# A change to a kernel

A Trainium2 kernel in raw Bass. Each change is traced through the code before it is run; then its result is given, and at the end why.

## The inputs

The reference program's inputs, by name, type and shape:

~~~text
x: float32 [2, 1024, 256]
ctx_1024: float32 [2, 77, 256]
mask_1x1xSxS2_bk1: bool [1, 1, 1024, 77]
L0_attn_attention_mask: int32 [4, 1024]
L0_attn_Wk: float32 [256, 256]
L0_attn_bk: float32 [256]
L0_attn_Wka: float32 [256, 256]
L0_attn_bka: float32 [256]
L0_attn_Wv: float32 [256, 256]
L0_attn_bv: float32 [256]
L0_attn_gamma: float32 [256]
L0_attn_beta: float32 [256]
L0_xattn_W_q: float32 [256, 256]
L0_xattn_W_k: float32 [256, 256]
L0_xattn_W_v: float32 [256, 256]
L0_xattn_W_o: float32 [256, 256]
L0_ffn_router_w: float32 [8, 256]
L0_ffn_router_b: float32 [8]
L0_ffn_w1: float32 [8, 1024, 256]
L0_ffn_b1: float32 [8, 1024]
L0_ffn_w2: float32 [8, 256, 1024]
L0_ffn_b2: float32 [8, 256]
L0_ffn_ln_w: float32 [256]
L0_ffn_ln_b: float32 [256]
~~~

## The kernel

This version passes the check below. Parts that the changes do not touch are left out, as marked.

~~~python
from contextlib import ExitStack
import concourse.bass as bass
from concourse import mybir
F32 = mybir.dt.float32
BF16 = mybir.dt.bfloat16
I32 = mybir.dt.int32
U32 = mybir.dt.uint32
U8 = mybir.dt.uint8
ALU = mybir.AluOpType
ACT = mybir.ActivationFunctionType
AX = mybir.AxisListType
P = 128
B, S, D = 2, 1024, 256
T = B * S
KD = D // P
TILES = T // P
CT = 4
CHUNK = CT * P
CPB = S // CHUNK
CHUNKS = T // CHUNK
SC = 77
HEADS, DK = 16, 16
HC = P // DK
HG = 4
VW = DK + 1
E, FF = 8, 1024
KF = FF // P
TOPK = 2
SLOT_TILES = TOPK * T // P + E - 1
XS_TILES = SLOT_TILES + 1
EPS = 1e-5
EPS_FFN = 1e-12
MASKED = -1e30
QUADS = HEADS // 4
STEPS = CT * QUADS
RING = 4
CARRIES = 2 * CHUNKS + 1
GROUPS = TILES // CT
def decoder_layer(nc, x, ctxT, maskT, wk, bk, wka, bka, wv, bv, gamma, beta, wq, wxk, wxv, wo,
                  rw, rb, w1, b1, w2, b2, lnw, lnb, out):
    xs = nc.dram_tensor("sorted_tokens", [XS_TILES * P, D], F32).ap()
    ys = nc.dram_tensor("sorted_outputs", [SLOT_TILES * P, D], F32).ap()
    x_rows = x.rearrange("(t p) d -> p t d", p=P)
    out_rows = out.rearrange("(t p) d -> p t d", p=P)
    xs_tiles = xs.rearrange("(t p) d -> p t d", p=P)
    ys_tiles = ys.rearrange("(t p) d -> p t d", p=P)
    with ExitStack() as ctx:
        def sb(name, shape, dt=F32):
            return ctx.enter_context(nc.sbuf_tensor(name, shape, dt))
        def sem(name):
            return ctx.enter_context(nc.semaphore(name))
        W1 = sb("expert_w1", [P, E * KD * FF])
        W2 = sb("expert_w2", [P, E * KF * D])
        LATE = sb("front_weights_then_b1", [P, E * FF])
        X2 = sb("x2", [P, TILES, D])
        R = sb("work", [P, 5888])
        w1_v = W1[:, :].rearrange("p (e k f) -> p e k f", e=E, k=KD)
        w2_v = W2[:, :].rearrange("p (e k n) -> p e k n", e=E, k=KF)
        EW = KD * FF
        EARLY = 5
        def slot(n):
            t, m = (W1, n) if n < 6 else (W2, n - 6)
            return t[:, EARLY * EW + m * 1024:EARLY * EW + (m + 1) * 1024]
        def by_tile(ap):
            return ap.rearrange("p (j d) -> p j d", j=CT)
        def by_chunk(ap):
            return ap.rearrange("p (k n) -> p k n", k=KD)
# ... lines 68 to 77 left out
        r2 = by_tile(slot(8))
        x1 = by_tile(slot(9))
        x2c = by_tile(slot(10))
        qT = by_chunk(slot(11))
        off = [0]
        def late(n):
            off[0] += n
            return LATE[:, off[0] - n:off[0]]
        def late_w():
            return late(KD * D).rearrange("p (k n) -> p k n", k=KD)
# ... lines 88 to 91 left out
        rw_s = late(KD * E).rearrange("p (k e) -> p k e", k=KD)
        rb_s = late(E)
# ... lines 94 to 99 left out
        x2T = by_chunk(R[:, 4304:5328])
# ... lines 101 to 128 left out
        LN1, LN2, LN3 = norms
# ... lines 130 to 136 left out
        logits = sb("logits", [P, TILES, E])
# ... lines 138 to 141 left out
        def tmp(*shape):
            n = 1
            for m in shape:
                n *= m
            at[0] += n
            assert at[0] <= 3840
            v = R[:, at[0] - n:at[0]]
            if len(shape) == 2:
                v = v.rearrange("p (a b) -> p a b", a=shape[0])
            return v
# ... lines 152 to 154 left out
        both = tmp(TILES, E)
# ... lines 156 to 171 left out
        pa = ctx.enter_context(nc.psum_tensor("psum_a", [P, KD, 512], F32))
        pb = ctx.enter_context(nc.psum_tensor("psum_b", [P, KD, 512], F32))
        pc = ctx.enter_context(nc.psum_tensor("psum_c", [P, KD, 512], F32))
        pv = ctx.enter_context(nc.psum_tensor("psum_v", [P, 512], F32))
        pm = ctx.enter_context(nc.psum_tensor("psum_m", [P, 512], F32))
# ... lines 177 to 199 left out
        def _(sp):
# ... lines 201 to 208 left out
            for dst, src in ((wxk_s, wxk), (wxv_s, wxv), (wq_s, wq), (wo_s, wo)):
                sp.dma_start(dst, src.rearrange("(k p) n -> p k n", p=P)).then_inc(ctx_in, 16)
            sp.dma_start(rw_s, rw.rearrange("(k p) e -> p k e", p=P)).then_inc(ctx_in, 16)
            sp.dma_start(rb_s, rb.partition_broadcast(P)).then_inc(ctx_in, 16)
            sp.wait_ge(zero_made, 1)
            sp.dma_start(xs_tiles, zero_t.rearrange("p (a d) -> p a d", a=1).to_broadcast([P, XS_TILES, D])).then_inc(pads_zeroed, 16)
            for e in range(EARLY):
                sp.dma_start(w1_v[:, e], w1[e].rearrange("(k p) f -> p k f", p=P)).then_inc(experts_in, 16)
                sp.dma_start(w2_v[:, e], w2[e].rearrange("(k p) d -> p k d", p=P)).then_inc(experts_in, 16)
            with sp.Fori(0, CHUNKS - 1) as it:
                sp.wait_ge(x_free, it + 1)
                sp.dma_start(xc, x_rows[:, bass.ds(it * CT + CT, CT), :]).then_inc(x_in, 16)
            sp.wait_ge(lg_ready, CHUNKS)
            sp.wait_ge(x2_kept, CHUNKS)
            for e in range(EARLY, E):
                sp.dma_start(w1_v[:, e], w1[e].rearrange("(k p) f -> p k f", p=P)).then_inc(experts_in, 16)
# ... lines 225 to 232 left out
            with sp.Fori(1, SLOT_TILES) as t:
                sp.wait_ge(xt_mm, t + 1)
                sp.dma_start(xt, xs_tiles[:, bass.ds(t + 1, 1), :]).then_inc(xt_in, 16)
                sp.wait_ge(y_ready, t)
                sp.dma_start(ys_tiles[:, bass.ds(t - 1, 1), :], yt).then_inc(y_out, 16)
            sp.wait_ge(y_ready, SLOT_TILES)
            sp.dma_start(ys_tiles[:, SLOT_TILES - 1, :], yt).then_inc(y_out, 16)
# ... lines 240 to 247 left out
        def _(pool):
# ... lines 249 to 258 left out
                               pattern=[[0, HG], [-1, SC]], channel_multiplier=1).then_inc(made, 1)
            pool.affine_select(out=hmask, in_=hmask, compare_op=ALU.is_ge, fill=0.0, base=0,
                               pattern=[[-DK, HC]], channel_multiplier=1).then_inc(made, 1)
            pool.wait_ge(made, 8)
            pool.affine_select(out=hmask, in_=hmask, compare_op=ALU.is_ge, fill=0.0, base=DK - 1,
                               pattern=[[DK, HC]], channel_multiplier=-1).then_inc(made, 1)
            def rsqrt(norm, count):
                pool.wait_ge(norm["var_ready"], count)
                pool.tensor_tensor(norm["rstd"][:, :], norm["veps"][:, :], mhalf[:, :], ALU.pow).then_inc(norm["rstd_ready"], 1)
            def self_attention(n):
                rsqrt(LN1, n + 1)
                pool.wait_ge(key_sum, n + 1)
                pool.tensor_tensor(kexp, kexp, keysT, ALU.mult).then_inc(kk_ready, 1)
                rsqrt(LN2, n + 1)
                pool.wait_ge(x1_ready, n + 1)
                pool.tensor_copy(X2[:, bass.ds(n * CT, CT), :], x1).then_inc(x1_kept, 1)
            def cross_attention(it):
                rsqrt(LN3, it + 1)
                pool.wait_ge(x2_ready, it + 1)
                pool.tensor_copy(X2[:, bass.ds(it * CT, CT), :], x2c).then_inc(x2_kept, 1)
            pool.wait_ge(pads_zeroed, 16)
            self_attention(0)
            with pool.Fori(0, CHUNKS - 1) as it:
                self_attention(it + 1)
                cross_attention(it)
            cross_attention(CHUNKS - 1)
            pool.wait_ge(lg_ready, CHUNKS)
            pool.iota(tau, pattern=[[1, XS_TILES], [0, E]], base=0, channel_multiplier=0,
                      allow_small_or_imprecise_dtypes=True).then_inc(route_consts, 1)
            pool.iota(rev, pattern=[[-1, E]], base=E, channel_multiplier=0,
                      allow_small_or_imprecise_dtypes=True).then_inc(route_consts, 1)
            pool.memset(ones_m, 1.0).then_inc(route_consts, 1)
            pool.memset(ones_r, 1.0).then_inc(route_consts, 1)
            pool.wait_ge(route_consts, 4)
            pool.affine_select(out=tri, in_=ones_m, compare_op=ALU.is_gt, fill=0.0, base=0,
# ... lines 294 to 296 left out
            for t in range(TILES):
                for c in range(TOPK):
                    pool.indirect_dma_start(xs, bass.IndirectOffsetOnAxis(where[c][:, t:t + 1], 0), X2[:, t, :],
                                            None).then_inc(scattered, 16)
            pool.wait_ge(y_out, 16 * SLOT_TILES)
            def gather(g):
                for t in range(g * CT, g * CT + CT):
                    for c in range(TOPK):
                        pool.indirect_dma_start(y_of[c][:, t, :], None, ys,
                                                bass.IndirectOffsetOnAxis(where[c][:, t:t + 1], 0)).then_inc(gathered[t], 16)
            for g in range(GROUPS + 2):
                if g < GROUPS:
# ... lines 309 to 314 left out
        def _(act):
            act.wait_ge(consts_in, 5 * 16)
            act.mul(bka_s[:, :], bka_s[:, :], D ** -0.5).then_inc(bka_ready, 1)
            act.wait_ge(bka_ready, 1)
            def normalised(n):
                act.wait_ge(hT_mm, n + 1)
                for k in range(KD):
                    last = act.activation(hT[:, k, :], pb[:, k, :], ACT.Identity, scale=gam[:, k:k + 1],
                                          bias=bet[:, k:k + 1])
                last.then_inc(hT_ready, 1)
            def keys(n):
                act.wait_ge(k_mm, n + 1)
                for k in range(KD):
                    last = act.activation(keysT[:, k, :], pb[:, k, :], ACT.Identity, bias=bk_s[:, k:k + 1])
                last.then_inc(kT_ready, 1)
            def key_weights(n):
                act.wait_ge(ka_mm, n + 1)
                for k in range(KD):
                    last = act.activation(kexp[:, k, :], pb[:, k, :], ACT.Exp, scale=D ** -0.5, bias=bka_s[:, k:k + 1])
                last.then_inc(kexp_ready, 1)
            def x1_features(n):
                act.wait_ge(x1T_mm, n + 1)
                act.activation(x1T, pb[:, :, :], ACT.Copy).then_inc(x1T_ready, 1)
            def queries(n):
                act.wait_ge(q_mm, n + 1)
                act.activation(qT, pb[:, :, :], ACT.Copy).then_inc(qT_ready, 1)
            def cross_attention(it, nxt):
                def turned_probs(h):
                    act.wait_ge(pT_mm, it * STEPS + h + 1)
                    act.activation(probT[0:SC, h % RING], pc[0:SC, h % 2, :].rearrange("p (h q) -> p h q", h=HG),
                                   ACT.Copy).then_inc(pT_ready, 1)
                def turned_heads(j):
                    act.wait_ge(mT_mm, it * CT + j + 1)
                    act.activation(mergedT[:, j % 2], pm[:, 0:D].rearrange("p (k q) -> p k q", k=KD),
                                   ACT.Copy).then_inc(mT_ready, 1)
                for h in range(STEPS):
                    act.wait_ge(sub_ready, it * STEPS + h + 1)
                    act.activation(prob[:, h % RING], prob[:, h % RING], ACT.Exp, scale=DK ** -0.5).then_inc(exp_ready, 1)
                    if h >= 1:
                        turned_probs(h - 1)
                    if h >= QUADS and h % QUADS == 1:
                        turned_heads(h // QUADS - 1)
                    if nxt is not None:
                        if h == 1:
                            normalised(nxt)
                        if h == 2:
                            keys(nxt)
                        if h == 3:
                            key_weights(nxt)
                        if h == AT_X1T + 1:
                            x1_features(nxt)
                turned_probs(STEPS - 1)
                turned_heads(CT - 1)
                if nxt is not None:
                    queries(nxt)
                act.wait_ge(x2T_mm, it + 1)
                act.activation(x2T, pa[:, :, :], ACT.Copy).then_inc(x2T_ready, 1)
            for stage in (normalised, keys, key_weights, x1_features, queries):
                stage(0)
            with act.Fori(0, CHUNKS - 1) as it:
                cross_attention(it, it + 1)
            cross_attention(CHUNKS - 1, None)
            act.wait_ge(route, ROUTE_DIFF)
            act.activation(ex, ex, ACT.Exp).then_inc(ex_ready, 1)
            with act.Fori(0, SLOT_TILES) as t:
                for n in range(2):
                    act.wait_ge(hb_ready, t * 2 + n + 1)
                    act.activation(hg[:, n * 512:(n + 1) * 512], hb[:, n * 512:(n + 1) * 512],
                                   ACT.Gelu).then_inc(hg_ready, 1)
                act.wait_ge(hgT_mm, t * 2 + 1)
                act.activation(hgT[:, 0:KF // 2, :], pb[:, 0, :].rearrange("p (k q) -> p k q", k=KF // 2),
                               ACT.Copy).then_inc(hgT_ready, 1)
        @block.vector
        def _(dve):
            def moments(norm, src, eps, count):
                stats = norm["stats"]
                for j in range(CT):
                    last = dve.bn_stats(stats[:, j, :], src[:, j, :])
                last.then_inc(norm["stats_done"], 1)
                mean_e, mean_o, var_e, var_o = stats[:, :, 1], stats[:, :, 4], stats[:, :, 2], stats[:, :, 5]
                dve.wait_ge(norm["stats_done"], count)
                dve.tensor_tensor(norm["mdiff"][:, :], mean_e, mean_o, ALU.subtract)
                dve.tensor_tensor(norm["msum"][:, :], mean_e, mean_o, ALU.add)
                dve.scalar_tensor_tensor(norm["vsum"][:, :], var_e, D * eps, var_o, ALU.add,
                                         ALU.add).then_inc(norm["moments_done"], 1)
                dve.wait_ge(norm["moments_done"], 2 * count - 1)
                dve.scalar_tensor_tensor(norm["msq"][:, :], norm["mdiff"][:, :], 0.25, norm["mdiff"][:, :], ALU.mult, ALU.mult)
                dve.tensor_scalar(norm["mean"][:, :], norm["msum"][:, :], 0.5, None, ALU.mult).then_inc(norm["moments_done"], 1)
                dve.wait_ge(norm["moments_done"], 2 * count)
                dve.scalar_tensor_tensor(norm["veps"][:, :], norm["vsum"][:, :], 1.0 / D, norm["msq"][:, :], ALU.mult,
                                         ALU.add).then_inc(norm["var_ready"], 1)
            def normalise(norm, src, dst, count, done):
                dve.wait_ge(norm["rstd_ready"], count)
                for j in range(CT):
                    last = dve.tensor_scalar(dst[:, j, :], src[:, j, :], norm["mean"][:, j:j + 1], norm["rstd"][:, j:j + 1],
                                             ALU.subtract, ALU.mult)
                last.then_inc(done, 1)
            dve.wait_ge(ctx_in, 8 * 16)
            dve.tensor_scalar(mask_b[0:SC, :], mask_raw, MASKED, None, ALU.mult).then_inc(mask_made, 1)
            dve.memset(vaug[0:SC], 1.0).then_inc(mask_made, 1)
            dve.wait_ge(made, MADE)
# ... lines 416 to 428 left out
            def kept_in(n):
                return bass.ds(n + 1 + (n % CPB) * CHUNKS, 1)
            def input_moments(n):
                dve.wait_ge(x_in, n * 16 + 16)
                moments(LN1, xc, EPS, n + 1)
            def input_normalise(n):
                normalise(LN1, xc, h0, n + 1, h0_ready)
            def sum_weights(n):
                dve.tensor_copy(start[:, :, :], carry[:, bass.ds(n, 1)].rearrange("p a s k -> p (a s) k")).then_inc(started, 1)
                dve.wait_ge(kexp_ready, n + 1)
                dve.wait_ge(started, n + 1)
                for k in range(KD):
                    last = dve.tensor_tensor_scan(csum[:, k, :], one_s, kexp[:, k, :], start[:, 0, k:k + 1], ALU.mult, ALU.add)
                last.then_inc(key_sum, 1)
                dve.wait_ge(key_sum, n + 1)
            def invert(n, part):
                cols = slice(part % 2 * CHUNK // 2, (part % 2 + 1) * CHUNK // 2)
                dve.reciprocal(kw[:, part // 2, cols], csum[:, part // 2, cols]).then_inc(recip_ready, 1)
            def weigh_keys(n):
                dve.wait_ge(recip_ready, n * 4 + 4)
                dve.wait_ge(kk_ready, n + 1)
                dve.tensor_tensor(kw, kw, kexp, ALU.mult).then_inc(kw_ready, 1)
            def pool_keys(n):
                dve.wait_ge(kw_ready, n + 1)
                for k in range(KD):
                    last = dve.tensor_tensor_scan(pooled[:, k, :], one_s, kw[:, k, :], start[:, 1, k:k + 1], ALU.mult, ALU.add)
                last.then_inc(pooled_ready, 1)
                dve.wait_ge(pooled_ready, n + 1)
                dve.tensor_copy(carry[:, kept_in(n), 0].rearrange("p a k -> p (a k)"), csum[:, :, CHUNK - 1])
                dve.tensor_copy(carry[:, kept_in(n), 1].rearrange("p a k -> p (a k)"), pooled[:, :, CHUNK - 1])
            def times_values(n):
                dve.wait_ge(v_mm, n + 1)
                for k in range(KD):
                    last = dve.scalar_tensor_tensor(attnT[:, k, :], pb[:, k, :], bv_s[:, k:k + 1], pooled[:, k, :],
                                                    ALU.add, ALU.mult)
                last.then_inc(attn_ready, 1)
            def x1_moments(n):
                dve.wait_ge(at_mm, n + 1)
                dve.tensor_tensor(h0, pb_t, xc, ALU.add).then_inc(x_free, 1)
                dve.wait_ge(x_free, n + 1)
                moments(LN2, h0, EPS, n + 1)
            def x1_normalise(n):
                normalise(LN2, h0, x1, n + 1, x1_ready)
            def cross_attention(it, nxt):
                def residual(j):
                    dve.wait_ge(x1_kept, it + 1)
                    dve.wait_ge(o_mm, it * CT + j + 1)
                    dve.tensor_tensor(r2[:, j, :], pm[:, D:2 * D], X2[:, bass.ds(it * CT + j, 1), :].rearrange("p a d -> p (a d)"),
                                      ALU.add).then_inc(r2_ready, 1)
                def normalise_heads(j):
                    dve.wait_ge(pv_mm, it * CT + j + 1)
                    sums = pv[:, 0:HEADS * VW].rearrange("p (h v) -> p h v", h=HEADS)
                    dve.reciprocal(psum_r[:, :], sums[:, :, DK]).then_inc(rec_ready, 1)
                    dve.wait_ge(rec_ready, it * CT + j + 1)
                    dve.scalar_tensor_tensor(pscale[:, :], smax[:, j % 2, :], MASKED / 10, psum_r[:, :], ALU.is_gt,
                                             ALU.mult).then_inc(scale_ready, 1)
                    dve.wait_ge(scale_ready, it * CT + j + 1)
                    dve.tensor_tensor(merged[:, j % 2, :].rearrange("p (h v) -> p h v", h=HEADS), sums[:, :, 0:DK],
                                      pscale[:, :].rearrange("p (h v) -> p h v", v=1).to_broadcast([P, HEADS, DK]),
                                      ALU.mult).then_inc(merged_ready, 1)
                for h in range(STEPS):
                    j, quad = divmod(h, QUADS)
                    scores = pa[:, h % 2, 0:HG * SC].rearrange("p (h k) -> p h k", h=HG)
                    top = smax[:, j % 2, quad * HG:(quad + 1) * HG]
                    dve.wait_ge(s_mm, it * STEPS + h + 1)
                    dve.tensor_reduce(top, scores, AX.X, ALU.max).then_inc(max_ready, 1)
                    dve.wait_ge(max_ready, it * STEPS + h + 1)
                    dve.tensor_tensor(prob[:, h % RING], scores,
                                      top.rearrange("p (h k) -> p h k", k=1).to_broadcast([P, HG, SC]),
                                      ALU.subtract).then_inc(sub_ready, 1)
                    if h >= QUADS and quad == 0:
                        normalise_heads(j - 1)
                    if h >= QUADS and quad == QUADS - 1:
                        residual(j - 1)
                    if nxt is not None:
                        if h == 0:
                            input_moments(nxt)
                            input_normalise(nxt)
                        if h == 4:
                            sum_weights(nxt)
                        if h in (5, 6):
                            invert(nxt, 2 * (h - 5))
                            invert(nxt, 2 * (h - 5) + 1)
                        if h == 7:
                            weigh_keys(nxt)
                            pool_keys(nxt)
                        if h == AT_TURN:
                            times_values(nxt)
                        if h == AT_TURN + 1:
                            x1_moments(nxt)
                        if h == AT_TURN + 2:
                            x1_normalise(nxt)
                normalise_heads(CT - 1)
                residual(CT - 1)
                dve.wait_ge(r2_ready, it * CT + CT)
                moments(LN3, r2, EPS, it + 1)
                normalise(LN3, r2, x2c, it + 1, x2_ready)
                dve.wait_ge(lg_mm, it + 1)
                dve.wait_ge(x2_kept, it + 1)
                dve.tensor_tensor(logits[:, bass.ds(it * CT, CT), :], pm[:, 0:CT * E].rearrange("p (j e) -> p j e", j=CT),
                                  rb_s.rearrange("p (j e) -> p j e", j=1).to_broadcast([P, CT, E]),
                                  ALU.add).then_inc(lg_ready, 1)
            input_moments(0)
            input_normalise(0)
            sum_weights(0)
            for part in range(4):
                invert(0, part)
            for stage in (weigh_keys, pool_keys, times_values, x1_moments, x1_normalise):
                stage(0)
            with dve.Fori(0, CHUNKS - 1) as it:
                cross_attention(it, it + 1)
            cross_attention(CHUNKS - 1, None)
            steps = [0]
            def then(ins):
                steps[0] += 1
                ins.then_inc(route, 1)
                dve.wait_ge(route, steps[0])
            def per_e(ap):
                return ap.rearrange("p (a e) -> p a e", a=1).to_broadcast([P, TILES, E])
            def per_t(ap):
                return ap.rearrange("p (t e) -> p t e", e=1).to_broadcast([P, TILES, E])
            dve.wait_ge(lg_ready, CHUNKS)
            dve.wait_ge(route_consts, 5)
            lg = logits[:, :, :]
            for c, (src, top) in enumerate(((lg, m1), (rest, m2))):
                then(dve.tensor_reduce(top, src, AX.X, ALU.max))
# ... lines 555 to 558 left out
                if c == 0:
                    then(dve.scalar_tensor_tensor(rest, hot[0], -3e38, lg, ALU.mult, ALU.add))
            then(dve.tensor_tensor(both, hot[0], hot[1], ALU.add))
            assert steps[0] == ROUTE_BOTH
            then(dve.tensor_tensor(ex, m2, m1, ALU.subtract))
# ... lines 564 to 588 left out
            then(dve.tensor_reduce(tilef, tge, AX.X, ALU.add))
            dve.tensor_scalar(expert_of[:, :], tilef, float(E - 1), None, ALU.min).then_inc(table_ready, 1)
            dve.wait_ge(table_ready, 1)
            dve.wait_ge(ex_ready, 1)
# ... lines 593 to 597 left out
            def copy_xtT(n):
                dve.wait_ge(xt_mm, n)
                dve.tensor_copy(xtT, pm[:, 0:D].rearrange("p (k q) -> p k q", k=KD)).then_inc(xt_ready, 1)
            def hidden(t, e):
                for n in range(2):
                    dve.wait_ge(h_mm, t * 2 + n + 1)
                    dve.tensor_tensor(hb[:, n * 512:(n + 1) * 512], pa[:, n, :],
                                      b1_s[:, bass.ds(e, 1), n * 512:(n + 1) * 512].rearrange("p a f -> p (a f)"),
                                      ALU.add).then_inc(hb_ready, 1)
                copy_xtT(t + 2)
            def copy_hgT(t):
                dve.wait_ge(hgT_mm, t * 2 + 2)
                dve.tensor_copy(hgT[:, KF // 2:KF, :],
                                pb[:, 1, :].rearrange("p (k q) -> p k q", k=KF // 2)).then_inc(hgT_ready, 1)
            def finish_tile(n, e):
                dve.wait_ge(y_mm, n)
                dve.tensor_tensor(yt, pv[:, 0:D], b2_s[:, bass.ds(e, 1), :].rearrange("p a d -> p (a d)"),
                                  ALU.add).then_inc(y_ready, 1)
            def expert(t):
                return nc.values_load(expert_of[0:1, bass.ds(t, 1)], engines=[mybir.EngineType.DVE], min_val=0, max_val=E - 1,
                                      skip_runtime_bounds_check_because="the table is clamped to the experts")
# ... lines 619 to 630 left out
            def step(ins):
                fs[0] += 1
                ins.then_inc(fin_step, 1)
                dve.wait_ge(fin_step, fs[0])
# ... lines 635 to 647 left out
            def scale_and_add(g):
                dve.wait_ge(LN1["rstd_ready"], CHUNKS + g + 1)
                for j in range(CT):
                    last = dve.scalar_tensor_tensor(zed[:, j, :], acc[g % 2][:, j, :], LN1["mean"][:, j:j + 1], lnw_s,
                                                    ALU.subtract, ALU.mult)
                step(dve.tensor_tensor(fin[:, g * CT:(g + 1) * CT, :], X2[:, g * CT:(g + 1) * CT, :],
                                       lnb_s.rearrange("p (j d) -> p j d", j=1).to_broadcast([P, CT, D]), ALU.add))
                for j in range(CT):
                    last = dve.scalar_tensor_tensor(fin[:, g * CT + j, :], zed[:, j, :], LN1["rstd"][:, j:j + 1],
                                                    fin[:, g * CT + j, :], ALU.mult, ALU.add)
                step(last)
                moments(LN2, fin[:, g * CT:(g + 1) * CT, :], EPS, CHUNKS + g + 1)
            def finish(g):
                rows = fin[:, g * CT:(g + 1) * CT, :]
                normalise(LN2, rows, rows, CHUNKS + g + 1, fin_ready)
# ... lines 663 to 669 left out
        def _(pe):
# ... lines 671 to 683 left out
            def project(dst, w, src):
                for c in range(KD):
                    for k in range(KD):
                        last = pe.matmul(dst[:, c, :], w[:, k, c * P:(c + 1) * P], src[:, k, :], start=(k == 0),
                                         stop=(k == KD - 1))
                return last
            def to_features(dst, src):
                for j in range(CT):
                    for k in range(KD):
                        last = pe.transpose(dst[:, k, j * P:(j + 1) * P], src[:, j, k * P:(k + 1) * P], ident[:, :])
                return last
            def normalised(n):
                pe.wait_ge(h0_ready, n + 1)
                to_features(pb, h0).then_inc(hT_mm, 1)
            def keys(n):
                pe.wait_ge(hT_ready, n + 1)
                project(pb, wk_s, hT).then_inc(k_mm, 1)
            def key_weights(n):
                pe.wait_ge(kT_ready, n + 1)
                project(pb, wka_s, keysT).then_inc(ka_mm, 1)
            def values(n):
                pe.wait_ge(kexp_ready, n + 1)
                project(pb, wv_s, hT).then_inc(v_mm, 1)
            def turn_attention(n):
                pe.wait_ge(attn_ready, n + 1)
                for j in range(CT):
                    for k in range(KD):
                        last = pe.transpose(pb_t[:, j, k * P:(k + 1) * P], attnT[:, k, j * P:(j + 1) * P], ident[:, :])
                last.then_inc(at_mm, 1)
            def x1_features(n):
                pe.wait_ge(x1_ready, n + 1)
                to_features(pb, x1).then_inc(x1T_mm, 1)
            def queries(n):
                pe.wait_ge(x1T_ready, n + 1)
                project(pb, wq_s, x1T).then_inc(q_mm, 1)
            def cross_attention(it, nxt):
                b = it // CPB
                def scores(h):
                    j, quad = divmod(h, QUADS)
                    half, g = divmod(quad, HC // HG)
                    if h >= 2:
                        pe.wait_ge(sub_ready, it * STEPS + h - 1)
                    dst = pa[:, h % 2, 0:HG * SC]
                    pe.matmul(dst, qT[:, half, j * P:(j + 1) * P],
                              kbd[:, bass.ds(b, 1), half, g * HG:(g + 1) * HG, :].rearrange("p a h k -> p (a h k)"),
                              start=True, stop=False)
                    pe.matmul(dst, mask_b[0:SC, bass.ds((it % CPB) * CHUNK + j * P, P)],
                              eye4[0:SC, :, :].rearrange("p h k -> p (h k)"), start=False, stop=True).then_inc(s_mm, 1)
                def turn_probs(h):
                    pe.wait_ge(exp_ready, it * STEPS + h + 1)
                    if h >= 2:
                        pe.wait_ge(pT_ready, it * STEPS + h - 1)
                    for n in range(HG):
                        last = pe.transpose(pc[0:SC, h % 2, n * P:(n + 1) * P], prob[:, h % RING, n, :], ident[:, :])
                    last.then_inc(pT_mm, 1)
                def weigh_values(h):
                    j, quad = divmod(h, QUADS)
                    pe.wait_ge(pT_ready, it * STEPS + h + 1)
                    if quad == 0 and j >= 1:
                        pe.wait_ge(merged_ready, it * CT + j)
                    for n in range(HG):
                        head = quad * HG + n
                        last = pe.matmul(pv[:, head * VW:(head + 1) * VW], probT[0:SC, h % RING, n, :],
                                         vaug[0:SC, bass.ds(b, 1), head, :].rearrange("p a v -> p (a v)"),
                                         start=True, stop=True)
                    if quad == QUADS - 1:
                        last.then_inc(pv_mm, 1)
                def turn_heads(j):
                    pe.wait_ge(merged_ready, it * CT + j + 1)
                    for k in range(KD):
                        last = pe.transpose(pm[:, k * P:(k + 1) * P], merged[:, j % 2, k * P:(k + 1) * P], ident[:, :])
                    last.then_inc(mT_mm, 1)
                def project_out(j):
                    pe.wait_ge(mT_ready, it * CT + j + 1)
                    if j >= 1:
                        pe.wait_ge(r2_ready, it * CT + j)
                    for k in range(KD):
                        last = pe.matmul(pm[:, D:2 * D], mergedT[:, j % 2, k, :], wo_s[:, k, :], start=(k == 0),
                                         stop=(k == KD - 1))
                    last.then_inc(o_mm, 1)
# ... lines 764 to 767 left out
                for h in range(STEPS):
                    if h + 2 < STEPS:
                        scores(h + 2)
                    if h + 1 < STEPS:
                        turn_probs(h + 1)
                    weigh_values(h)
                    if h >= QUADS and h % QUADS == 0:
                        turn_heads(h // QUADS - 1)
                    if h >= QUADS and h % QUADS == 1:
                        project_out(h // QUADS - 1)
                    if nxt is not None:
                        if h == 0:
                            normalised(nxt)
                        if h == 1:
                            keys(nxt)
                        if h == 2:
                            key_weights(nxt)
                        if h == 4:
                            values(nxt)
                        if h == AT_TURN:
                            turn_attention(nxt)
                        if h == AT_X1T:
                            x1_features(nxt)
                turn_heads(CT - 1)
                if nxt is not None:
                    queries(nxt)
                project_out(CT - 1)
                pe.wait_ge(x2_ready, it + 1)
                to_features(pa, x2c).then_inc(x2T_mm, 1)
                pe.wait_ge(x2T_ready, it + 1)
                for j in range(CT):
                    for k in range(KD):
                        last = pe.matmul(pm[:, j * E:(j + 1) * E], x2T[:, k, j * P:(j + 1) * P], rw_s[:, k, :],
                                         start=(k == 0), stop=(k == KD - 1))
                last.then_inc(lg_mm, 1)
            for stage in (normalised, keys, key_weights, values, turn_attention, x1_features, queries):
                stage(0)
            with pe.Fori(0, CHUNKS - 1) as it:
                cross_attention(it, it + 1)
            cross_attention(CHUNKS - 1, None)
            pe.wait_ge(route_consts, 5)
            pe.wait_ge(route, ROUTE_BOTH)
            chosen = both.rearrange("p t e -> p (t e)")
            pe.matmul(pv[:, 0:P], tri, chosen, start=True, stop=True)
            pe.matmul(pv[:, P:2 * P], ones_m, chosen, start=True, stop=True).then_inc(count_mm, 1)
            def expert(t):
                return nc.values_load(expert_of[0:1, bass.ds(t, 1)], engines=[mybir.EngineType.PE], min_val=0, max_val=E - 1,
                                      skip_runtime_bounds_check_because="the table is clamped to the experts")
            def turn_rows(n):
                pe.wait_ge(xt_in, n * 16)
                for k in range(KD):
                    last = pe.transpose(pm[:, k * P:(k + 1) * P], xt[:, k * P:(k + 1) * P], ident[:, :])
                last.then_inc(xt_mm, 1)
            def up(t, e):
                pe.wait_ge(xt_ready, t + 1)
                for n in range(2):
                    for k in range(KD):
                        last = pe.matmul(pa[:, n, :], xtT[:, k, :],
                                         w1_v[:, bass.ds(e, 1), k, n * 512:(n + 1) * 512].rearrange("p a f -> p (a f)"),
                                         start=(k == 0), stop=(k == KD - 1))
                    last.then_inc(h_mm, 1)
            def down(n, e):
                pe.wait_ge(hgT_ready, n * 2)
                for k in range(KF):
                    last = pe.matmul(pv[:, 0:D], hgT[:, k, :], w2_v[:, bass.ds(e, 1), k, :].rearrange("p a d -> p (a d)"),
                                     start=(k == 0), stop=(k == KF - 1))
                last.then_inc(y_mm, 1)
            def turn_hidden(t):
                for n in range(2):
                    pe.wait_ge(hg_ready, t * 2 + n + 1)
                    for k in range(KF // 2):
                        q = n * (KF // 2) + k
                        last = pe.transpose(pb[:, n, k * P:(k + 1) * P], hg[:, q * P:(q + 1) * P], ident[:, :])
                    last.then_inc(hgT_mm, 1)
            pe.wait_ge(table_ready, 1)
# ... lines 843 to 846 left out
            turn_hidden(0)
            with pe.Fori(1, SLOT_TILES) as t:
                e_before = expert(t - 1)
                e = expert(t)
                up(t, e)
                turn_rows(t + 2)
                down(t, e_before)
                turn_hidden(t)
            down(SLOT_TILES, expert(SLOT_TILES - 1))
MADE = 9
AT_TURN, AT_X1T = 8, 10
ROUTE_BOTH = 12
ROUTE_DIFF = 13
ROUTE_STEPS = ROUTE_DIFF + 14 + 2 * TOPK + 2 + 3
def kernel(**inputs):
    import numpy as np
    import concourse.bacc as bacc
    from concourse.bass_utils import run_bass_kernel_spmd
    def a(name, pre="L0_"):
        return np.asarray(inputs[pre + name])
    def turned(w, *axes):
        return np.ascontiguousarray(w.transpose(*axes)) if axes else np.ascontiguousarray(w.T)
# ... lines 869 to 881 left out
    args = {n: nc.dram_tensor(f"in_{n}", v.shape, mybir.dt.from_np(v.dtype), kind="ExternalInput").ap()
            for n, v in arrays.items()}
    result = nc.dram_tensor("out", (T, D), F32, kind="ExternalOutput").ap()
# ... lines 885 to 888 left out
~~~

## The check

Each version is built for the chip and then run in the instruction-level simulator with its race detector on. The run must end, and the outputs must be finite and agree with the reference within bounds. A version can fail by a data race, a semaphore race, a deadlock, NaN or inf, wrong values, a read of memory that it has not written, or a refusal by the build. The simulator fills memory that was never written with NaN and refuses most reads of bytes that still belong to an earlier tile. The race detector takes semaphore waits and drains, with what follows from them, as order. Queue order serves between TensorE's matmuls and transposes, except in the row-tile case below; on another engine it does not order a compute instruction's write after an earlier compute instruction's read, whatever the distance. It also counts as data races, when nothing orders them, two engines on one PSUM bank and 32-partition quadrant, reads included; two matmuls from different row tiles of one tiling mode into one bank and quadrant; and two Pool instructions in which different Q7 cores both read or both write the same 16 partitions, the cores being counted from each operand's start partition. A wait on an engine's compute instruction covers its earlier compute instructions. Most reads of SBUF or PSUM bytes last written under another tensor's name are refused, padding included.

## Change 1, to the kernel above

~~~diff
--- before.py
+++ after.py
@@ -265,23 +265,26 @@
             def rsqrt(norm, count):
                 pool.wait_ge(norm["var_ready"], count)
                 pool.tensor_tensor(norm["rstd"][:, :], norm["veps"][:, :], mhalf[:, :], ALU.pow).then_inc(norm["rstd_ready"], 1)
-            def self_attention(n):
+            def output(it):
+                rsqrt(LN3, it + 1)
+                pool.wait_ge(x2_ready, it + 1)
+                pool.tensor_copy(X2[:, bass.ds(it * CT, CT), :], x2c).then_inc(x2_kept, 1)
+            def self_attention(n, prev=None):
                 rsqrt(LN1, n + 1)
+                if prev is not None:
+                    output(prev)
                 pool.wait_ge(key_sum, n + 1)
                 pool.tensor_tensor(kexp, kexp, keysT, ALU.mult).then_inc(kk_ready, 1)
                 rsqrt(LN2, n + 1)
                 pool.wait_ge(x1_ready, n + 1)
                 pool.tensor_copy(X2[:, bass.ds(n * CT, CT), :], x1).then_inc(x1_kept, 1)
-            def cross_attention(it):
-                rsqrt(LN3, it + 1)
-                pool.wait_ge(x2_ready, it + 1)
-                pool.tensor_copy(X2[:, bass.ds(it * CT, CT), :], x2c).then_inc(x2_kept, 1)
             pool.wait_ge(pads_zeroed, 16)
             self_attention(0)
-            with pool.Fori(0, CHUNKS - 1) as it:
-                self_attention(it + 1)
-                cross_attention(it)
-            cross_attention(CHUNKS - 1)
+            self_attention(1)
+            with pool.Fori(1, CHUNKS - 1) as it:
+                self_attention(it + 1, it - 1)
+            output(CHUNKS - 2)
+            output(CHUNKS - 1)
             pool.wait_ge(lg_ready, CHUNKS)
             pool.iota(tau, pattern=[[1, XS_TILES], [0, E]], base=0, channel_multiplier=0,
                       allow_small_or_imprecise_dtypes=True).then_inc(route_consts, 1)
@@ -338,7 +341,10 @@
             def queries(n):
                 act.wait_ge(q_mm, n + 1)
                 act.activation(qT, pb[:, :, :], ACT.Copy).then_inc(qT_ready, 1)
-            def cross_attention(it, nxt):
+            def output_features(it):
+                act.wait_ge(x2T_mm, it + 1)
+                act.activation(x2T, pb[:, :, :], ACT.Copy).then_inc(x2T_ready, 1)
+            def cross_attention(it, nxt, prev):
                 def turned_probs(h):
                     act.wait_ge(pT_mm, it * STEPS + h + 1)
                     act.activation(probT[0:SC, h % RING], pc[0:SC, h % 2, :].rearrange("p (h q) -> p h q", h=HG),
@@ -352,28 +358,30 @@
                     act.activation(prob[:, h % RING], prob[:, h % RING], ACT.Exp, scale=DK ** -0.5).then_inc(exp_ready, 1)
                     if h >= 1:
                         turned_probs(h - 1)
-                    if h >= QUADS and h % QUADS == 1:
+                    if h >= QUADS and h % QUADS == 2:
                         turned_heads(h // QUADS - 1)
                     if nxt is not None:
-                        if h == 1:
+                        if h == 3:
                             normalised(nxt)
-                        if h == 2:
+                        if h == 4:
                             keys(nxt)
-                        if h == 3:
+                        if h == 5:
                             key_weights(nxt)
-                        if h == AT_X1T + 1:
+                        if h == 15:
                             x1_features(nxt)
+                    if prev is not None and h == 7:
+                        output_features(prev)
                 turned_probs(STEPS - 1)
                 turned_heads(CT - 1)
                 if nxt is not None:
                     queries(nxt)
-                act.wait_ge(x2T_mm, it + 1)
-                act.activation(x2T, pa[:, :, :], ACT.Copy).then_inc(x2T_ready, 1)
             for stage in (normalised, keys, key_weights, x1_features, queries):
                 stage(0)
-            with act.Fori(0, CHUNKS - 1) as it:
-                cross_attention(it, it + 1)
-            cross_attention(CHUNKS - 1, None)
+            cross_attention(0, 1, None)
+            with act.Fori(1, CHUNKS - 1) as it:
+                cross_attention(it, it + 1, it - 1)
+            cross_attention(CHUNKS - 1, None, CHUNKS - 2)
+            output_features(CHUNKS - 1)
             act.wait_ge(route, ROUTE_DIFF)
             act.activation(ex, ex, ACT.Exp).then_inc(ex_ready, 1)
             with act.Fori(0, SLOT_TILES) as t:
@@ -469,7 +477,18 @@
                 moments(LN2, h0, EPS, n + 1)
             def x1_normalise(n):
                 normalise(LN2, h0, x1, n + 1, x1_ready)
-            def cross_attention(it, nxt):
+            def output_moments(it):
+                dve.wait_ge(r2_ready, it * CT + CT)
+                moments(LN3, r2, EPS, it + 1)
+            def output_normalise(it):
+                normalise(LN3, r2, x2c, it + 1, x2_ready)
+            def route_logits(it):
+                dve.wait_ge(lg_mm, it + 1)
+                dve.wait_ge(x2_kept, it + 1)
+                dve.tensor_tensor(logits[:, bass.ds(it * CT, CT), :], pb[:, 0, 0:CT * E].rearrange("p (j e) -> p j e", j=CT),
+                                  rb_s.rearrange("p (j e) -> p j e", j=1).to_broadcast([P, CT, E]),
+                                  ALU.add).then_inc(lg_ready, 1)
+            def cross_attention(it, nxt, prev):
                 def residual(j):
                     dve.wait_ge(x1_kept, it + 1)
                     dve.wait_ge(o_mm, it * CT + j + 1)
@@ -496,38 +515,38 @@
                     dve.tensor_tensor(prob[:, h % RING], scores,
                                       top.rearrange("p (h k) -> p h k", k=1).to_broadcast([P, HG, SC]),
                                       ALU.subtract).then_inc(sub_ready, 1)
-                    if h >= QUADS and quad == 0:
+                    if h >= QUADS and quad == 1:
                         normalise_heads(j - 1)
                     if h >= QUADS and quad == QUADS - 1:
                         residual(j - 1)
                     if nxt is not None:
-                        if h == 0:
+                        if h == 1:
                             input_moments(nxt)
+                        if h == 2:
                             input_normalise(nxt)
+                        if h == 6:
+                            sum_weights(nxt)
+                        if h in (7, 8, 9, 10):
+                            invert(nxt, h - 7)
+                        if h == 10:
+                            weigh_keys(nxt)
+                        if h == 11:
+                            pool_keys(nxt)
+                        if h == 12:
+                            times_values(nxt)
+                        if h == 13:
+                            x1_moments(nxt)
+                        if h == 14:
+                            x1_normalise(nxt)
+                    if prev is not None:
+                        if h == 3:
+                            output_moments(prev)
                         if h == 4:
-                            sum_weights(nxt)
-                        if h in (5, 6):
-                            invert(nxt, 2 * (h - 5))
-                            invert(nxt, 2 * (h - 5) + 1)
-                        if h == 7:
-                            weigh_keys(nxt)
-                            pool_keys(nxt)
-                        if h == AT_TURN:
-                            times_values(nxt)
-                        if h == AT_TURN + 1:
-                            x1_moments(nxt)
-                        if h == AT_TURN + 2:
-                            x1_normalise(nxt)
+                            output_normalise(prev)
+                        if h == 8:
+                            route_logits(prev)
                 normalise_heads(CT - 1)
                 residual(CT - 1)
-                dve.wait_ge(r2_ready, it * CT + CT)
-                moments(LN3, r2, EPS, it + 1)
-                normalise(LN3, r2, x2c, it + 1, x2_ready)
-                dve.wait_ge(lg_mm, it + 1)
-                dve.wait_ge(x2_kept, it + 1)
-                dve.tensor_tensor(logits[:, bass.ds(it * CT, CT), :], pm[:, 0:CT * E].rearrange("p (j e) -> p j e", j=CT),
-                                  rb_s.rearrange("p (j e) -> p j e", j=1).to_broadcast([P, CT, E]),
-                                  ALU.add).then_inc(lg_ready, 1)
             input_moments(0)
             input_normalise(0)
             sum_weights(0)
@@ -535,9 +554,13 @@
                 invert(0, part)
             for stage in (weigh_keys, pool_keys, times_values, x1_moments, x1_normalise):
                 stage(0)
-            with dve.Fori(0, CHUNKS - 1) as it:
-                cross_attention(it, it + 1)
-            cross_attention(CHUNKS - 1, None)
+            cross_attention(0, 1, None)
+            with dve.Fori(1, CHUNKS - 1) as it:
+                cross_attention(it, it + 1, it - 1)
+            cross_attention(CHUNKS - 1, None, CHUNKS - 2)
+            output_moments(CHUNKS - 1)
+            output_normalise(CHUNKS - 1)
+            route_logits(CHUNKS - 1)
             steps = [0]
             def then(ins):
                 steps[0] += 1
@@ -701,8 +724,10 @@
             def key_weights(n):
                 pe.wait_ge(kT_ready, n + 1)
                 project(pb, wka_s, keysT).then_inc(ka_mm, 1)
-            def values(n):
+            def values(n, prev=None):
                 pe.wait_ge(kexp_ready, n + 1)
+                if prev is not None:
+                    pe.wait_ge(lg_ready, prev + 1)
                 project(pb, wv_s, hT).then_inc(v_mm, 1)
             def turn_attention(n):
                 pe.wait_ge(attn_ready, n + 1)
@@ -716,7 +741,17 @@
             def queries(n):
                 pe.wait_ge(x1T_ready, n + 1)
                 project(pb, wq_s, x1T).then_inc(q_mm, 1)
-            def cross_attention(it, nxt):
+            def output_features(it):
+                pe.wait_ge(x2_ready, it + 1)
+                to_features(pb, x2c).then_inc(x2T_mm, 1)
+            def route_logits(it):
+                pe.wait_ge(x2T_ready, it + 1)
+                for j in range(CT):
+                    for k in range(KD):
+                        last = pe.matmul(pb[:, 0, j * E:(j + 1) * E], x2T[:, k, j * P:(j + 1) * P], rw_s[:, k, :],
+                                         start=(k == 0), stop=(k == KD - 1))
+                last.then_inc(lg_mm, 1)
+            def cross_attention(it, nxt, prev):
                 b = it // CPB
                 def scores(h):
                     j, quad = divmod(h, QUADS)
@@ -776,35 +811,36 @@
                     if h >= QUADS and h % QUADS == 1:
                         project_out(h // QUADS - 1)
                     if nxt is not None:
-                        if h == 0:
+                        if h == 1:
                             normalised(nxt)
-                        if h == 1:
+                        if h == 2:
                             keys(nxt)
-                        if h == 2:
+                        if h == 3:
                             key_weights(nxt)
-                        if h == 4:
-                            values(nxt)
-                        if h == AT_TURN:
+                    if prev is not None:
+                        if h == 5:
+                            output_features(prev)
+                        if h == 6:
+                            route_logits(prev)
+                    if nxt is not None:
+                        if h == 8:
+                            values(nxt, prev)
+                        if h == 11:
                             turn_attention(nxt)
-                        if h == AT_X1T:
+                        if h == 13:
                             x1_features(nxt)
                 turn_heads(CT - 1)
                 if nxt is not None:
                     queries(nxt)
                 project_out(CT - 1)
-                pe.wait_ge(x2_ready, it + 1)
-                to_features(pa, x2c).then_inc(x2T_mm, 1)
-                pe.wait_ge(x2T_ready, it + 1)
-                for j in range(CT):
-                    for k in range(KD):
-                        last = pe.matmul(pm[:, j * E:(j + 1) * E], x2T[:, k, j * P:(j + 1) * P], rw_s[:, k, :],
-                                         start=(k == 0), stop=(k == KD - 1))
-                last.then_inc(lg_mm, 1)
             for stage in (normalised, keys, key_weights, values, turn_attention, x1_features, queries):
                 stage(0)
-            with pe.Fori(0, CHUNKS - 1) as it:
-                cross_attention(it, it + 1)
-            cross_attention(CHUNKS - 1, None)
+            cross_attention(0, 1, None)
+            with pe.Fori(1, CHUNKS - 1) as it:
+                cross_attention(it, it + 1, it - 1)
+            cross_attention(CHUNKS - 1, None, CHUNKS - 2)
+            output_features(CHUNKS - 1)
+            route_logits(CHUNKS - 1)
             pe.wait_ge(route_consts, 5)
             pe.wait_ge(route, ROUTE_BOTH)
             chosen = both.rearrange("p t e -> p (t e)")
@@ -854,7 +890,6 @@
                 turn_hidden(t)
             down(SLOT_TILES, expert(SLOT_TILES - 1))
 MADE = 9
-AT_TURN, AT_X1T = 8, 10
 ROUTE_BOTH = 12
 ROUTE_DIFF = 13
 ROUTE_STEPS = ROUTE_DIFF + 14 + 2 * TOPK + 2 + 3
~~~

### Trace

1. Hunks in order.
 - Pool: `output(it)` (LN3 rstd, X2, x2_kept) moves inside `self_attention(n, prev)` after `rsqrt(LN1, ...)`. Loop trips are now 1..2, since CHUNKS = 2048/512 = 4.
 - ACT: x2T is read from pb, not pa, at h = 7 of the next chunk. `turned_heads` moves to quad 2; normalised, keys, key_weights and x1_features move to h = 3, 4, 5, 15.
 - DVE: the LN3 moments, normalise and logits become `output_moments`, `output_normalise`, `route_logits` at h = 3, 4, 8 of the next chunk. Logits are read from pb[:, 0, 0:32]. `normalise_heads` moves to quad 1 and the self-attention stages are respread.
 - PE: `values` gains a wait on lg_ready. `output_features` and `route_logits` write pb at h = 5, 6. Other stages move to h = 1, 2, 3, 8, 11, 13.
 - Chunk 0 is peeled and a tail is added on ACT, DVE and PE. AT_TURN and AT_X1T are deleted.

2. Trip counts. Pool runs self(0), self(1), self(2, 0), self(3, 1), output(2), output(3). DVE, ACT and PE run chunks (0,1,None), (1,2,0), (2,3,1), (3,None,2), then the tail for 3. Each output index 0..3 occurs once per engine in rising order. x2_ready, x2_kept, x2T_mm, x2T_ready, lg_mm and lg_ready each reach 4, and the closing waits on lg_ready and x2_kept ask for 4.

3. Can Pool's new order stall? For chunk 1, Pool needs LN1 var_ready 3 (DVE h = 1), LN3 var_ready 1 (h = 3), x2_ready 1 (h = 4), key_sum 3 (h = 6), LN2 var_ready 3 (h = 13), x1_ready 3 (h = 14). DVE produces these in exactly that order. DVE's own waits on Pool (LN1 rstd at h = 2, LN3 rstd at h = 4, x1_kept in the residuals from h = 7 on, x2_kept at h = 8, kk_ready at h = 10, LN2 rstd at h = 14) each follow what Pool needs first.

4. PE against DVE and ACT, early steps.
 - PE h = 1 waits for h0_ready from DVE h = 2, which needs s_mm 3. `scores(2)` was issued at PE h = 0.
 - PE h = 2 needs hT_ready from ACT h = 3. That needs hT_mm from PE h = 1 and exp(3), which needs `scores(3)`, issued at PE h = 1.
 - PE h = 3 needs kT_ready from ACT h = 4, which needs k_mm from PE h = 2.
 - PE h = 4 calls `weigh_values(4)` with merged_ready it*4+1. `normalise_heads(0)` now runs at DVE h = 5, needing s_mm 6 (`scores(5)`, PE h = 3) and pv_mm (PE h = 3). No circle.
 - PE h = 5 `project_out(0)` needs ACT h = 6 `turned_heads(0)`, fed by PE h = 4.

5. Middle and late steps.
 - PE h = 5 `output_features` needs x2_ready from DVE h = 4. ACT h = 7 turns it, and PE h = 6 `route_logits` waits for that. ACT h = 7 needs exp(7) from `scores(7)`, PE h = 5.
 - DVE h = 8 needs lg_mm from PE h = 6. PE h = 8 waits lg_ready; DVE h = 8 needs s_mm 9, issued at PE h = 6.
 - PE h = 8 also waits merged_ready it*4+2, made at DVE h = 9 from `scores(9)`, PE h = 7.
 - PE h = 11 needs attn_ready from DVE h = 12, whose `scores(12)` went out at PE h = 10. v_mm came from h = 8.
 - PE h = 12 needs merged_ready it*4+3: DVE h = 13 runs `normalise_heads(2)` before `x1_moments`, and `scores(13)` was issued at PE h = 11 ahead of `turn_attention`.
 - PE h = 13 needs x1_ready from DVE h = 14, with `scores(14)` from PE h = 12. ACT h = 15 copies x1T. After the loop, PE's `turn_heads(3)`, `queries` and `project_out(3)` meet ACT's order.

6. Is pb overwritten while ACT still reads the key weights? PE writes them at h = 3 and ACT reads them at its h = 5. PE's next pb write is h = 5, with no wait naming kexp_ready. Before it, `turn_probs(6)` waits exp_ready it*16+7, which ACT posts at h = 6, behind `key_weights`. A wait on an engine's compute instruction covers its earlier compute instructions, so both banks are free.

7. The rest of pb. `route_logits` follows x2T_ready, after ACT's read. DVE reads bank 0 after lg_mm. `values(nxt, prev)` waits `lg_ready, prev + 1`, so PE cannot share the bank with that DVE read, the PSUM collision the Trainium skill's PSUM page warns about. For it = 0, prev is None and kexp_ready covers ACT's read. In chunk 3, h = 5 follows ACT's read of queries(3) through exp_ready. In the tail x2_ready 4 lies behind DVE `route_logits(2)`. The four logit groups run one after another, so the bank-wide clear by `start` harms no open sum.

8. The removed x2_ready wait formerly kept `scores(0)` of the next chunk off pa while DVE read steps 14 and 15. Is it covered now? PE's `turn_heads(3)` waits merged_ready it*4+4, posted by `normalise_heads(3)` after the h = 15 subtract. The same wait frees pv for `weigh_values(0)`; pT_ready 16 frees pc.

9. Bank pm with `normalise_heads` and `turned_heads` a step later. `residual(0)` reads at DVE h = 7; `turn_heads(1)` waits merged_ready from DVE h = 9. ACT's `turned_heads(1)` follows mT_mm, hence that residual; `project_out` waits mT_ready and `residual` waits o_mm. The last `turn_heads(3)` follows `residual(2)` at h = 15.

10. r2 now lives into the next chunk. `output_normalise(prev)` reads it at h = 4 and `residual(0)` rewrites r2[:, 0] at h = 7. DVE queue order alone is not enough, but the max_ready waits of h = 5, 6 and 7 are on later DVE instructions and cover the reads. smax and merged alternate by j % 2 and are consumed before reuse.

11. x2c: the next write is the following chunk's h = 4. `route_logits(prev)` has waited x2_kept (Pool's read) and lg_mm (PE's read). x2T: ACT's rewrite waits x2T_mm, issued after PE's previous logits matmuls. X2: Pool overwrites chunk prev only after x2_ready, behind all four residual reads; `residual` of chunk it still waits x1_kept it+1.

12. Self-attention buffers. Inverts at h = 7..10 post four recip_ready before `weigh_keys` waits n*4+4. `start` is rewritten only at the next h = 6. h0 at h = 2 follows at_mm and earlier self waits; x1 at h = 14 follows x1_kept at h = 7.

13. After the loop, SP loads over the slots and LATE on lg_ready 4 and x2_kept 4, together behind every reader of x2c, rw_s and rb_s. The slot aliases (lines 68 to 77) and PE's opening (764 to 767) are left out and not guessed at. `it - 1` in an index resembles SP's `t - 1`. No printed line still uses AT_TURN or AT_X1T.

14. Nothing printed leaves a cycle or an open pair. The riskiest new access is PE's `to_features(pb, x2c)` at h = 5 over ACT's key-weight read, closed by `pe.wait_ge(exp_ready, it * STEPS + h + 1)` in `turn_probs(6)`. The next is `values`, closed by its lg_ready wait. The forecast is a pass, with residual risk in the unseen aliases.

Verdict before the run: it passes the check (chance of passing: 88 in 100).

### Result

The version passed the check.

## Why change 1 passed

A near version failed with a data race:

~~~text
PsumBankConflict: PSUM bank conflict (core 0): PE WRITE(psum_v) and the earlier DVE READ(psum_v) both use PSUM bank 6, partitions 0-31, and nothing orders them: the earlier instruction is DVE instruction #205 and engine PE is only synchronized with DVE instructions through #203.
Prior Instruction I-1205 : DVE TensorTensor out=[dt.float32@logits_set:R[DVE_tmp_1210][[128, 128], [1, 32]]] in=[dt.float32@psum_v_set+480:[[512, 128], [1, 32]], dt.float32@front_weights_then_b1_set+6916:[[8192, 128], [0, 4], [1, 8]]] op=AluOpType.add  update:S[lg_ready]++1
[cut]
~~~

From that version to this one:

~~~diff
--- before.py
+++ after.py
@@ -36,5 +36,4 @@
 RING = 4
 CARRIES = 2 * CHUNKS + 1
-AT_LG = 512 - CT * E
 GROUPS = TILES // CT
 def decoder_layer(nc, x, ctxT, maskT, wk, bk, wka, bka, wv, bv, gamma, beta, wq, wxk, wxv, wo,
@@ -487,5 +486,5 @@
                 dve.wait_ge(lg_mm, it + 1)
                 dve.wait_ge(x2_kept, it + 1)
-                dve.tensor_tensor(logits[:, bass.ds(it * CT, CT), :], pv[:, AT_LG:].rearrange("p (j e) -> p j e", j=CT),
+                dve.tensor_tensor(logits[:, bass.ds(it * CT, CT), :], pb[:, 0, 0:CT * E].rearrange("p (j e) -> p j e", j=CT),
                                   rb_s.rearrange("p (j e) -> p j e", j=1).to_broadcast([P, CT, E]),
                                   ALU.add).then_inc(lg_ready, 1)
@@ -545,5 +544,5 @@
                         if h == 4:
                             output_normalise(prev)
-                        if h == 9:
+                        if h == 8:
                             route_logits(prev)
                 normalise_heads(CT - 1)
@@ -726,6 +725,8 @@
                 pe.wait_ge(kT_ready, n + 1)
                 project(pb, wka_s, keysT).then_inc(ka_mm, 1)
-            def values(n):
+            def values(n, prev=None):
                 pe.wait_ge(kexp_ready, n + 1)
+                if prev is not None:
+                    pe.wait_ge(lg_ready, prev + 1)
                 project(pb, wv_s, hT).then_inc(v_mm, 1)
             def turn_attention(n):
@@ -748,5 +749,5 @@
                 for j in range(CT):
                     for k in range(KD):
-                        last = pe.matmul(pv[:, AT_LG + j * E:AT_LG + (j + 1) * E], x2T[:, k, j * P:(j + 1) * P], rw_s[:, k, :],
+                        last = pe.matmul(pb[:, 0, j * E:(j + 1) * E], x2T[:, k, j * P:(j + 1) * P], rw_s[:, k, :],
                                          start=(k == 0), stop=(k == KD - 1))
                 last.then_inc(lg_mm, 1)
@@ -823,6 +824,6 @@
                             route_logits(prev)
                     if nxt is not None:
-                        if h == 7:
-                            values(nxt)
+                        if h == 8:
+                            values(nxt, prev)
                         if h == 11:
                             turn_attention(nxt)
~~~

The version holds because the router's logits now live in `pb[:, 0, 0:CT * E]`, and the next writer of that bank waits for their reader. PE writes them in `route_logits` at h = 6. DVE reads them at its h = 8 and posts `lg_ready`. `values(nxt, prev)` at PE h = 8 is the next PE write to `pb`, and it stands behind `pe.wait_ge(lg_ready, prev + 1)`. Before them, `output_features` at h = 5 overwrites the key weights only after `pe.wait_ge(exp_ready, it * STEPS + h + 1)` in `turn_probs(6)`, which follows ACT's `key_weights` at its h = 5.

The near version kept the logits in `pv[:, AT_LG:]`, the bank that `weigh_values` writes at every step, and DVE read them at h = 9. No PE wait named `lg_ready` there. The message shows the result: the read `psum_v_set+480`, which updates `lg_ready`, is DVE instruction #205, while PE was synchronized only through #203. The columns are disjoint from the heads' 0 to 271, but the bank and partitions are shared. The rule is in the check's text and in the Trainium skill's page on PSUM: two engines on one bank and quadrant collide, reads included. Which PE write met the read is cut off; likely a `weigh_values` matmul.

The trace in hindsight. The forecast was right. Steps 6 and 7 decided it: they close ACT's key-weight read through `exp_ready` it*16+7, and DVE's logits read through `lg_ready, prev + 1`. Step 5's order (PE h = 6, DVE h = 8, PE h = 8) recounts correctly and shows that the new wait closes no cycle. Step 8's cover for `pa`, merged_ready it*4+4 after the h = 15 subtract, also holds. Step 13 rested on left-out lines: the slot aliases and PE's lines in `cross_attention`. The pass settles those doubts for the simulator only; the chip was not run.

To carry over. When a PSUM result moves to another bank or a later step, list that bank's next writer on the other engine and find the wait that covers the last read, even where the columns are disjoint.
